# A change to a kernel

A Trainium2 kernel in Tile for eight cores. Each change is traced through the code before it is run; then its result is given, and at the end why.

## The inputs

From the reference program:

~~~python
kernel_name = 'mk_seq_postln_d1_jaxref_r4_702da6'
_drawn_inputs = setup_float32
def setup_float32(seed: int=0):
    np.random.seed(seed)
    _w = jnp.asarray
    def _L0_attn_setup():
        import jax, jax.numpy as jnp
        import numpy as np
        B, T, D = (4, 512, 256)
        def ste_sign(x):
            return jax.lax.stop_gradient(jnp.sign(x) - x) + x
        key = jax.random.key(0)
        kx, kq, kk, kv = jax.random.split(key, 4)
        return {'x': jax.random.normal(kx, (B, T, D), dtype=jnp.float32), 'bv_q': jax.random.normal(kq, (D,), dtype=jnp.float32) * 0.02, 'bv_k': jax.random.normal(kk, (D,), dtype=jnp.float32) * 0.02, 'bv_v': jax.random.normal(kv, (D,), dtype=jnp.float32) * 0.02}
    _L0_attn_in = _L0_attn_setup()
    def _L0_ffn_setup():
        import math
        import jax, jax.numpy as jnp
        import numpy as np
        CAPACITY_FACTOR = 1.25
        key = jax.random.key(0)
        ks = jax.random.split(key, 5)
        B, S, H, F, E = (4, 1024, 256, 256, 32)
        scale_in = 1.0 / math.sqrt(H)
        scale_mid = 1.0 / math.sqrt(F)
        return {'x': jax.random.normal(ks[0], (B, S, H), dtype=jnp.float32), 'w_router': jax.random.normal(ks[1], (H, E), dtype=jnp.float32) * scale_in, 'w_gate': jax.random.normal(ks[2], (E, H, F), dtype=jnp.float32) * scale_in, 'w_up': jax.random.normal(ks[3], (E, H, F), dtype=jnp.float32) * scale_in, 'w_down': jax.random.normal(ks[4], (E, F, H), dtype=jnp.float32) * scale_mid}
    _L0_ffn_in = _L0_ffn_setup()
    _d = {'L0_attn_x': _L0_attn_in['x'], 'L0_attn_bv_q': _L0_attn_in['bv_q'], 'L0_attn_bv_k': _L0_attn_in['bv_k'], 'L0_attn_bv_v': _L0_attn_in['bv_v'], 'L0_ffn_w_router': _L0_ffn_in['w_router'], 'L0_ffn_w_gate': _L0_ffn_in['w_gate'], 'L0_ffn_w_up': _L0_ffn_in['w_up'], 'L0_ffn_w_down': _L0_ffn_in['w_down']}
    _x0 = _d['L0_attn_x']
    _d['L0_attn_x'] = jax.random.normal(jax.random.fold_in(jax.random.key(0), 1), (4, 2048, 256), dtype=_x0.dtype)
    del _x0
    return _d
def setup_float32(seed=0):
    import zlib
    import numpy as np
    out = dict(_drawn_inputs(seed))
    spreads = {}
    factors = {}
    for name, (base, spread) in spreads.items():
        noise = np.random.default_rng([zlib.crc32(name.encode()), seed]).standard_normal(out[name].shape)
        drawn = base * np.exp(spread * noise) if base else spread * noise
        out[name] = jnp.asarray(drawn.astype(out[name].dtype))
    for name, factor in factors.items():
        out[name] = (out[name] * factor).astype(out[name].dtype)
    return out
def setup_inputs():
    return {k: jnp.asarray(v).astype(jnp.bfloat16) for k, v in setup_float32(0).items()}
~~~

## The kernel

This version passes the check below.

~~~python
from concourse import mybir
from concourse.libnrt import PhysicalAddress, get_dma_mask_from_physical, logical_to_physical_core_id
import concourse.bass as bass
G = [list(range(8))]
BF = mybir.dt.bfloat16
F16 = mybir.dt.float16
F32 = mybir.dt.float32
I32 = mybir.dt.int32
U32 = mybir.dt.uint32
ALU = mybir.AluOpType
AF = mybir.ActivationFunctionType
ET = mybir.EngineType
AX = mybir.AxisListType
EPS = 1e-5
MAGIC = 1.5 * 2.0**23
TINY = 2.0**-126
W = 64
NX = 7
NS = 512
NG = 2
ARMS = 512
CAP = 320.0
def input_shard_spec():
    return {"L0_attn_x": (("core_a", "core_b"), None, None)}
def kernel(tc, ins, outs):
    nc = tc.nc
    out = outs[0]
    x = ins["L0_attn_x"]
    bvq, bvk, bvv = ins["L0_attn_bv_q"], ins["L0_attn_bv_k"], ins["L0_attn_bv_v"]
    wr_d = ins["L0_ffn_w_router"]
    with (
        tc.sbuf_pool(name="keep", bufs=1) as keep,
        tc.psum_pool(name="ps", bufs=1) as ps,
    ):
        def bank_y(shape, dt, name):
            return ps.tile(shape, dt, name=name, tag="y", bufs=4)
        def bank_s(shape, dt, name):
            return ps.tile(shape, dt, name=name, tag="s", bufs=3)
        def bank_m(shape, dt, name):
            return ps.tile(shape, dt, name=name, tag="m", bufs=1)
        def kt(shape, dt, name):
            return keep.tile(shape, dt, name=name)
        wts = kt([128, 3, 32, 2, 256], BF, "wts")
        hb = kt([128, 8, 256], BF, "hb")
        logit = kt([128, 8, 32], F32, "logit")
        og = kt([128, 8, 2, 32], BF, "og")
        mx = kt([128, 8, 8], F32, "mx")
        mi = kt([128, 8, 8], U32, "mi")
        pk = kt([128, 40], F32, "pk")
        gpk = kt([128, 8, 40], F32, "gpk")
        slot = kt([128, 8], F32, "slot")
        ident = kt([128, 128], BF, "ident")
        identf = kt([16, 16], F32, "identf")
        ones = kt([128, 128], BF, "ones")
        ustr = kt([128, 128], BF, "ustr")
        usib = kt([128, 128], BF, "usib")
        dif = kt([128, 128], F32, "dif")
        maskb = kt([128, 192], BF, "maskb")
        mval = kt([128, 192], F32, "mval")
        iot8 = kt([128, 8], F32, "iot8")
        iotp = kt([128, 8], F32, "iotp")
        iot8h = kt([128, 8], F32, "iot8h")
        iote = kt([128, 32], F32, "iote")
        ioteu = kt([128, 32], U32, "ioteu")
        pidc = kt([128, 1], F32, "pidc")
        pc = kt([128, 1], F32, "pc")
        bc = kt([128, 1], F32, "bc")
        wcol = kt([128, 1], F32, "wcol")
        wc2 = kt([128, 1], F32, "wc2")
        sp = kt([128, 4], F32, "sp")
        io16 = kt([128, NS], F16, "io16")
        zero32 = kt([128, 32], F32, "zero32")
        wr = kt([128, 2, 32], BF, "wr")
        cq = kt([128, 2], F32, "cq")
        bvec = kt([128, 2, 2], BF, "bvec")
        bvb = kt([128, 256], BF, "bvb")
        early_cm = tc.sbuf_pool(name="early", bufs=1)
        early = early_cm.__enter__()
        xs = early.tile([128, 16, 256], BF, name="xs")
        vv = early.tile([128, 16, 256], BF, name="vv")
        st = early.tile([128, 2, 2048], BF, name="st")
        qt = early.tile([128, 2, 1024], BF, name="qt")
        xq = early.tile([128, 8, 256], BF, name="xq")
        man = tc.manual_schedule(engines={ET.PE, ET.Activation, ET.DVE, ET.Pool})
        man.__enter__()
        nc.vector.memset(ones[:], 1.0)
        warm = kt([128, 1], F32, "warm")
        nc.vector.memset(warm[:], 0.0)
        nc.scalar.activation(warm[:], warm[:], AF.Sigmoid)
        nc.gpsimd.iota(dif[:], pattern=[[1, 128]], base=0, channel_multiplier=-1, allow_small_or_imprecise_dtypes=True)
        nc.vector.tensor_scalar(ident[:], dif[:], 0.0, None, op0=ALU.is_equal)
        nc.scalar.dma_start(out=bvb[:], in_=bvv[:].rearrange("(o d) -> o d", o=1).to_broadcast([128, 256]))
        nc.scalar.dma_start(out=bvec[:, 0], in_=bvq[:].rearrange("(h p) -> p h", p=128))
        nc.scalar.dma_start(out=bvec[:, 1], in_=bvk[:].rearrange("(h p) -> p h", p=128))
        for c in range(4):
            nc.sync.dma_start(
                out=xs[:, 4 * c : 4 * c + 4],
                in_=x[0, 512 * c : 512 * c + 512].rearrange("(k p) d -> p k d", p=128),
            )
        nc.scalar.dma_start(out=wr[:], in_=wr_d[:].rearrange("(h p) e -> p h e", p=128))
        pid = nc.partition_id()
        par = pid & 1
        nc.scalar.dma_start(
            out=xq[:],
            in_=x[0].rearrange("(j a two) d -> two a j d", two=2, a=128)[bass.ds(par, 1)].rearrange("o a j d -> (o a) j d"),
        )
        for e4 in range(8):
            for m, nm in enumerate(("L0_ffn_w_gate", "L0_ffn_w_up", "L0_ffn_w_down")):
                nc.sync.dma_start(
                    out=wts[:, m, 4 * e4 : 4 * e4 + 4],
                    in_=ins[nm][4 * e4 : 4 * e4 + 4].rearrange("e (c p) f -> p e c f", p=128),
                )
        wu = bank_m([128, 128], F32, "wu")
        for _ in range(36):
            nc.tensor.matmul(wu[:], ones[:], ones[:], start=True, stop=True)
        def iota(t, pattern, mult, base=0):
            nc.gpsimd.iota(t, pattern=pattern, base=base, channel_multiplier=mult, allow_small_or_imprecise_dtypes=True)
        def sign_inplace(o, i):
            nc.vector.tensor_scalar(o, i, -TINY, TINY, op0=ALU.max, op1=ALU.min)
            nc.vector.tensor_scalar(o, o, 1.0 / TINY, None, op0=ALU.mult)
        sgs, tps = {}, {}
        def prep_sign(c):
            sgs[c] = early.tile([128, 4, 256], BF, name="sg", bufs=2)
            sign_inplace(sgs[c][:], xs[:, 4 * c : 4 * c + 4])
        def prep_tr(c):
            tps[c] = [bank_s([128, 4, 128], BF, "tp") for _ in range(2)]
            for h in range(2):
                for k in range(4):
                    nc.tensor.transpose(tps[c][h][:, k], sgs[c][:, k, 128 * h : 128 * h + 128], ident[:])
                o = st[:, h, 512 * c : 512 * c + 512]
                i = tps[c][h][:].rearrange("p k t -> p (k t)")
                if h == 0:
                    nc.scalar.copy(o, i)
                else:
                    nc.vector.tensor_copy(o, i)
        def prep_q(c):
            for h in range(2):
                nc.vector.tensor_scalar(
                    qt[:, h, 256 * c : 256 * c + 256],
                    st[:, h, 512 * c : 512 * c + 512].rearrange("p (i two) -> p two i", two=2)[:, bass.ds(par, 1)].rearrange("p o i -> p (o i)"),
                    cq[:, h : h + 1],
                    None,
                    op0=ALU.mult,
                )
        def prep_v(c):
            for k in range(4):
                nc.gpsimd.tensor_tensor(vv[:, 4 * c + k], xs[:, 4 * c + k], bvb[:], op=ALU.mult)
        prep_sign(0)
        prep_sign(1)
        sign_inplace(bvec[:], bvec[:])
        nc.vector.tensor_tensor(cq[:], bvec[:, 0], bvec[:, 1], op=ALU.mult)
        sign_inplace(bvb[:], bvb[:])
        iota(iot8[:], [[1, 8]], 0)
        iota(iotp[:], [[0, 4], [1, 2]], 0)
        iota(mval[:], [[2, 192]], -1, base=-128)
        nc.vector.tensor_copy(pidc[:], iot8[:, bass.ds(pid, 1)])
        nc.vector.tensor_copy(pc[:], iotp[:, bass.ds(pid, 1)])
        nc.vector.tensor_scalar(mval[:], mval[:], pc[:], 0.0, op0=ALU.add, op1=ALU.is_lt)
        nc.vector.tensor_scalar(maskb[:], mval[:], -30000.0, None, op0=ALU.mult)
        prep_tr(0)
        prep_q(0)
        prep_tr(1)
        prep_q(1)
        prep_v(0)
        prep_v(1)
        nc.vector.memset(zero32[:], 0.0)
        iota(iote[:], [[1, 32]], 0)
        iota(ioteu[:], [[1, 32]], 0)
        iota(wcol[:], [[1, 1]], 1)
        iota(io16[:], [[1, NS]], 0)
        iota(sp[:], [[128, 4]], 1)
        iota(iot8h[:], [[1, 4], [0, 2]], 0)
        nc.vector.tensor_scalar(ustr[:], dif[:], 0.0, None, op0=ALU.is_gt)
        nc.vector.tensor_scalar(identf[:], dif[0:16, 0:16], 0.0, None, op0=ALU.is_equal)
        nc.vector.tensor_scalar(bc[:], pidc[:], pc[:], 0.5, op0=ALU.subtract, op1=ALU.mult)
        nc.vector.tensor_scalar(usib[:], dif[:], pc[:], 0.0, op0=ALU.add, op1=ALU.is_gt)
        nc.vector.tensor_scalar(wc2[:], wcol[:], -float(W), -float(W + NS), op0=ALU.mult, op1=ALU.add)
        def rstd(mv, n, eps, name, eng=nc.gpsimd):
            v = keep.tile([128, n], F32, name=name + "v", bufs=2)
            t = keep.tile([128, n], F32, name=name + "t", bufs=2)
            y = keep.tile([128, n], F32, name=name + "y", bufs=2)
            nb = keep.tile([128, n], F32, name=name + "b", bufs=2)
            eng.tensor_scalar(v[:], mv[:, :, 1], eps, None, op0=ALU.add)
            eng.tensor_scalar(y[:].bitcast(I32), v[:].bitcast(I32), -0.5, 1597463007.0, op0=ALU.mult, op1=ALU.add)
            if eng is nc.gpsimd:
                eng.tensor_scalar(v[:], v[:], -0.5, None, op0=ALU.mult)
            for _ in range(3):
                eng.tensor_tensor(t[:], y[:], y[:], op=ALU.mult)
                if eng is nc.gpsimd:
                    eng.tensor_tensor(t[:], t[:], v[:], op=ALU.mult)
                    eng.tensor_scalar(t[:], t[:], 1.5, None, op0=ALU.add)
                    eng.tensor_tensor(y[:], t[:], y[:], op=ALU.mult)
                else:
                    eng.scalar_tensor_tensor(t[:], t[:], -0.5, v[:], op0=ALU.mult, op1=ALU.mult)
                    eng.scalar_tensor_tensor(y[:], t[:], 1.5, y[:], op0=ALU.add, op1=ALU.mult)
            if eng is nc.gpsimd:
                eng.tensor_tensor(nb[:], mv[:, :, 0], y[:], op=ALU.mult)
                eng.tensor_scalar(nb[:], nb[:], -1.0, None, op0=ALU.mult)
            else:
                eng.scalar_tensor_tensor(nb[:], mv[:, :, 0], -1.0, y[:], op0=ALU.mult, op1=ALU.mult)
            return y, nb
        def stats(src, mv):
            stt = keep.tile([128, 6], F32, name="bst", bufs=4)
            nc.vector.bn_stats(stt[:], src)
            nc.vector.bn_aggr(mv, stt[:])
        yts = {}
        mvs = {}
        ats = {}
        def qk(g, kb):
            base = 4 * g
            j0 = max(kb // 2, base)
            diag = kb // 2 >= base
            at = early.tile([128, 512], BF, name="at", bufs=4)
            n = 128 * (base + 4 - j0)
            q0 = 128 * j0
            sc = bank_s([128, 512], F32, "sc")
            for h in range(2):
                nc.tensor.matmul(
                    sc[:, 0:n], st[:, h, 128 * kb : 128 * kb + 128], qt[:, h, q0 : q0 + n],
                    start=h == 0, stop=(h == 1 and not diag),
                )
            if diag:
                m0 = 64 if kb % 2 == 0 else 0
                nc.tensor.matmul(sc[:, 0:128], ident[:], maskb[:, m0 : m0 + 128], start=False, stop=True)
            nc.scalar.activation(at[:, 0:n], sc[:, 0:n], AF.Sigmoid, scale=0.25)
            ats[g, kb] = at
        def av(g, kb):
            base = 4 * g
            j0 = max(kb // 2, base)
            if kb == 0:
                yts[g] = [bank_y([128, 2, 256], F32, "yacc") for _ in range(2)]
                mvs[g] = keep.tile([128, 4, 2], F32, name="mv1", bufs=2)
            yt, at = yts[g], ats[g, kb]
            for j in range(j0, base + 4):
                y = yt[(j - base) // 2]
                nc.tensor.matmul(
                    y[:, j % 2], at[:, 128 * (j - j0) : 128 * (j - j0) + 128], vv[:, kb],
                    start=kb == 0 and j % 2 == 0, stop=False, skip_group_check=True,
                )
                if kb == 2 * j + 1:
                    nc.tensor.matmul(y[:, j % 2], ident[:], xq[:, j], start=False, stop=True, skip_group_check=True)
            if kb % 4 == 3 and kb // 2 > base:
                for jj in range(2):
                    stats(yt[(kb // 2 - base) // 2][:, jj], mvs[g][:, kb // 2 - base - 1 + jj])
        nos, ois, exs, xts, pts, yTs = {}, {}, {}, {}, {}, {}
        def route(g):
            base = 4 * g
            js = slice(base, base + 4)
            rs, nb = rstd(mvs[g], 4, EPS, "r1")
            yield
            yield
            yield
            yield
            for jj in range(4):
                j = base + jj
                if jj % 2 == 0:
                    nc.scalar.activation(hb[:, j], yts[g][jj // 2][:, jj % 2], AF.Identity, scale=rs[:, jj : jj + 1], bias=nb[:, jj : jj + 1])
                else:
                    nc.vector.tensor_scalar(hb[:, j], yts[g][jj // 2][:, jj % 2], rs[:, jj : jj + 1], nb[:, jj : jj + 1], op0=ALU.mult, op1=ALU.add)
            yield
            tpb = bank_m([128, 4, 2, 128], BF, "tpb")
            for jj in range(4):
                for h in range(2):
                    nc.tensor.transpose(tpb[:, jj, h], hb[:, base + jj, 128 * h : 128 * h + 128], ident[:])
            ht = keep.tile([128, 4, 2, 128], BF, name="ht", bufs=1)
            nc.vector.tensor_copy(ht[:, 0:2], tpb[:, 0:2])
            nc.scalar.copy(ht[:, 2:4], tpb[:, 2:4])
            yield
            yield
            lg = bank_m([128, 4, 32], F32, "lg")
            for jj in range(4):
                for h in range(2):
                    nc.tensor.matmul(lg[:, jj], ht[:, jj, h], wr[:, h], start=h == 0, stop=h == 1)
            nc.vector.tensor_copy(logit[:, js], lg[:])
            yield
            for j in range(base, base + 4):
                nc.vector.max(mx[:, j], logit[:, j])
            for j in range(base, base + 4):
                nc.vector.max_index(mi[:, j], mx[:, j], logit[:, j])
            ib = ioteu[:].rearrange("p (o e) -> p o e", o=1).to_broadcast([128, 4, 32])
            mb = mi[:, js, 0:1].to_broadcast([128, 4, 32])
            nc.vector.tensor_tensor(og[:, js, 0], ib, mb, op=ALU.is_equal)
            nc.vector.tensor_tensor(og[:, js, 1], ib, mb, op=ALU.is_gt)
            yield
            yield
            rk = bank_m([128, 5, 2, 32], F32, "rk")
            for jj in range(4):
                j = base + jj
                nc.tensor.matmul(rk[:, 4], ones[:], og[:, j], start=jj == 0, stop=jj == 3, skip_group_check=True)
                nc.tensor.matmul(
                    rk[:, 0:4, 0], ones[:], og[:, j : j + 1, 1].to_broadcast([128, 4, 32]), start=False, stop=False, skip_group_check=True
                )
                if jj < 3:
                    nc.tensor.matmul(
                        rk[:, jj + 1 : 4, 0], ones[:], og[:, j : j + 1, 0].to_broadcast([128, 3 - jj, 32]), start=False, stop=False,
                        skip_group_check=True,
                    )
            nc.tensor.matmul(rk[:, 0:4, 0], ustr[:], og[:, js, 0], start=False, stop=True, skip_group_check=True)
            prod = keep.tile([128, 4, 32], F32, name="prod", bufs=2)
            nc.vector.tensor_tensor(prod[:], rk[:, 0:4, 0], og[:, js, 0], op=ALU.mult)
            nos[g] = no = keep.tile([128, 2, 32], F32, name=f"no{g}")
            nc.vector.tensor_copy(no[:], rk[:, 4])
            nc.vector.tensor_reduce(slot[:, js], prod[:], axis=AX.X, op=ALU.add)
            ois[g] = oi = keep.tile([1, 32], I32, name=f"oi{g}")
            nc.vector.tensor_copy(oi[:], no[0:1, 1])
            yield
        def dispatch(g):
            base = 4 * g
            xt = keep.tile([128, 2, NS + W], BF, name=f"xt{g}")
            nc.gpsimd.memset(xt[:, :, NS:], 0.0)
            pjs = []
            for jj in range(4):
                pj = keep.tile([128, NS], BF, name="pj", bufs=4)
                nc.vector.tensor_scalar(pj[:], io16[:], slot[:, base + jj : base + jj + 1], None, op0=ALU.is_equal)
                pjs.append(pj)
                if jj % 2:
                    yield
            xp = [bank_y([128, 512], F32, "xp") for _ in range(2)]
            for jj in range(4):
                for h in range(2):
                    nc.tensor.matmul(xp[h][:], hb[:, base + jj, 128 * h : 128 * h + 128], pjs[jj][:], start=jj == 0, stop=jj == 3)
            nc.vector.tensor_copy(xt[:, 0, 0:NS], xp[0][:])
            nc.scalar.copy(xt[:, 1, 0:NS], xp[1][:])
            xts[g] = xt
            yield
        def extras(g):
            no = nos[g]
            def col(name):
                return keep.tile([128, 32], F32, name=name, bufs=2)
            cnt, off = no[:, 0], no[:, 1]
            t0, nx, ei, ee, s0, s1, vvv = (col(n) for n in ("t0", "nx", "ei", "ee", "s0", "s1", "vvv"))
            es = keep.tile([128, 2], F32, name="es", bufs=2)
            nc.vector.tensor_scalar(t0[:], cnt, 1.0 / W, -(W + 1.0) / (2.0 * W), op0=ALU.mult, op1=ALU.add)
            nc.vector.tensor_scalar(t0[:], t0[:], MAGIC, None, op0=ALU.add)
            yield
            nc.vector.tensor_scalar(nx[:], t0[:], MAGIC, 0.0, op0=ALU.subtract, op1=ALU.max)
            nc.vector.tensor_tensor_scan(ei[:], nx[:], zero32[:], 0.0, op0=ALU.add, op1=ALU.add)
            yield
            nc.vector.tensor_tensor(ee[:], ei[:], nx[:], op=ALU.subtract)
            nc.vector.tensor_scalar(s0[:], ee[:], wcol[:], None, op0=ALU.is_le)
            yield
            nc.vector.scalar_tensor_tensor(s1[:], ei[:], wcol[:], s0[:], op0=ALU.is_gt, op1=ALU.mult)
            nc.vector.scalar_tensor_tensor(t0[:], s1[:], 1.0, iote[:], op0=ALU.mult, op1=ALU.mult, accum_out=es[:, 0:1])
            yield
            nc.vector.tensor_tensor(vvv[:], cnt, off, op=ALU.add)
            nc.vector.scalar_tensor_tensor(vvv[:], ee[:], float(W), vvv[:], op0=ALU.mult, op1=ALU.add)
            yield
            nc.vector.scalar_tensor_tensor(t0[:], vvv[:], wc2[:], s1[:], op0=ALU.add, op1=ALU.mult, accum_out=es[:, 1:2])
            nc.vector.tensor_scalar(es[:, 1:2], es[:, 1:2], float(NS), None, op0=ALU.add)
            yield
            yield
            yield
            yield
            exi = []
            for q in range(2):
                exp_ = bank_m([1, 16], F32, "exp")
                nc.tensor.matmul(exp_[:], es[0:16, q : q + 1], identf[:], start=True, stop=True)
                ex = keep.tile([1, 16], I32, name=f"ex{q}{g}")
                nc.vector.tensor_copy(ex[:], exp_[:])
                exi.append(ex)
            exs[g] = exi
        def unsort_prep(g):
            base = 4 * g
            js = slice(base, base + 4)
            hl = keep.tile([128, 2, 4], BF, name="hl", bufs=2)
            nc.vector.tensor_copy(hl[:, 0], slot[:, js])
            nc.vector.tensor_tensor(hl[:, 1], slot[:, js], hl[:, 0], op=ALU.subtract)
            yield
            yield
            srow = keep.tile([128, NS], F16, name="srow", bufs=1)
            sr = bank_m([128, 4, 128], F32, "sr")
            for k in range(4):
                for q in range(2):
                    nc.tensor.matmul(
                        sr[:, k], hl[:, q, k : k + 1].to_broadcast([128, 128]), ident[:], start=q == 0, stop=q == 1
                    )
            nc.scalar.copy(srow[:], sr[:].rearrange("p a b -> p (a b)"))
            pt = keep.tile([128, 4, NS], BF, name=f"pt{g}")
            for k in range(4):
                yield
                nc.vector.tensor_scalar(pt[:, k], srow[:], sp[:, k : k + 1], None, op0=ALU.is_equal)
            pts[g] = pt
        why = "window starts are prefix sums of token counts, at most 512; experts are at most 31"
        def gate_up(xt, pair):
            m = len(pair)
            gp = bank_s([128, 2, 4, W], F32, "gp")
            for s, (w, o) in enumerate(pair):
                for k in range(2):
                    for f in range(4):
                        nc.tensor.matmul(
                            gp[:, s, f], w[:, f // 2, k, (f % 2) * 128 : (f % 2) * 128 + 128],
                            xt[:, k, bass.ds(o, W)], start=k == 0 and f == 0 and s == 0, stop=k == 1 and f == 3 and s == m - 1,
                            skip_group_check=True,
                        )
            sl = keep.tile([128, 2, 2, W], BF, name="sl", bufs=3)
            hm = keep.tile([128, 2, 2, W], BF, name="hm", bufs=3)
            nc.scalar.activation(sl[:, 0:m], gp[:, 0:m, 0:2], AF.Silu)
            nc.vector.tensor_tensor(hm[:, 0:m], sl[:, 0:m], gp[:, 0:m, 2:4], op=ALU.mult)
            return hm
        def down(yT, pair, hm):
            yp = bank_y([128, 2, 2, W], F32, "yp")
            for s, (w, o) in enumerate(pair):
                for hh in range(2):
                    for k in range(2):
                        nc.tensor.matmul(
                            yp[:, s, hh], w[:, 2, k, 128 * hh : 128 * hh + 128], hm[:, s, k],
                            start=k == 0, stop=k == 1,
                        )
            for s, (w, o) in enumerate(pair):
                nc.scalar.copy(yT[:, :, bass.ds(o, W)], yp[:, s])
        def ffn(g):
            xt, oi = xts[g], ois[g]
            yTs[g] = yT = keep.tile([128, 2, NS + W], BF, name=f"yT{g}")
            pend = []
            fetched = []
            def step(pair):
                pend.append((pair, gate_up(xt, pair)))
                if len(pend) > 2:
                    p, hm = pend.pop(0)
                    down(yT, p, hm)
            ws = [keep.tile([128, 3, 2, 256], BF, name="wx", bufs=NX) for _ in range(NX)]
            def fetch():
                es_ = nc.values_load_multi_w_load_instructions(
                    exs[g][0][0:1, 0:NX], engines=[ET.SP], min_val=0, max_val=31, skip_runtime_bounds_check_because=why
                )[1]
                for i in range(NX):
                    for m, nm in enumerate(("L0_ffn_w_gate", "L0_ffn_w_up", "L0_ffn_w_down")):
                        nc.sync.dma_start(
                            out=ws[i][:, m], in_=ins[nm][bass.ds(es_[i], 1)].rearrange("o (c p) f -> p (o c) f", p=128)
                        )
            for grp in range(4):
                _, os_ = nc.values_load_multi_w_load_instructions(
                    oi[0:1, 8 * grp : 8 * grp + 8], engines=[ET.PE, ET.Activation], min_val=0, max_val=NS,
                    skip_runtime_bounds_check_because=why,
                )
                for q in range(4):
                    step([(wts[:, :, 8 * grp + 2 * q + i], os_[2 * q + i]) for i in range(2)])
                    if g in exs and not fetched:
                        fetched.append(1)
                        fetch()
                    yield
            assert fetched
            _, os_ = nc.values_load_multi_w_load_instructions(
                exs[g][1][0:1, 0:NX], engines=[ET.PE, ET.Activation], min_val=0, max_val=NS,
                skip_runtime_bounds_check_because=why,
            )
            for q in range((NX + 1) // 2):
                step([(ws[i], os_[i]) for i in range(2 * q, min(NX, 2 * q + 2))])
                yield
            for p, hm in pend:
                down(yT, p, hm)
            yield
        ga = kt([128, 8], F32, "ga")
        gate_ = [None]
        def gates():
            dl = late.tile([128, 8, 32], F32, name="dl")
            nc.vector.tensor_tensor(dl[:], logit[:], mx[:, :, 0:1].to_broadcast([128, 8, 32]), op=ALU.subtract)
            yield
            nc.scalar.activation(dl[:], dl[:], AF.Exp)
            yield
            zs = late.tile([128, 8], F32, name="zs")
            nc.vector.tensor_reduce(zs[:], dl[:], axis=AX.X, op=ALU.add)
            gate = late.tile([128, 8], F32, name="gate")
            nc.vector.reciprocal(gate[:], zs[:])
            nc.vector.tensor_scalar(gate[:], gate[:], 0.5, None, op0=ALU.mult)
            gate_[0] = gate
        def exchange():
            nc.vector.tensor_tensor(pk[:, 8:40], nos[0][:, 0], nos[1][:, 0], op=ALU.add)
            nc.vector.tensor_copy(pk[:, 0:8], mi[:, :, 0])
            with tc.collective(replica_groups=G, shared_outs=[gpk[:]], sems=1) as cc:
                (r1,) = cc.sems
                inc = cc.remote_dma_broadcast_einops(gpk[:], pk[:], remote_sem=r1, repeat="R p f -> S p R f")
                cc.wait_inc(r1, inc, acquire=[gpk[:]])
        def capacity():
            gate = gate_[0]
            same = late.tile([128, 8], F32, name="same")
            bef = late.tile([128, 8], F32, name="bef")
            odd = late.tile([128, 8], F32, name="odd")
            nc.vector.tensor_scalar(bef[:], iot8h[:], bc[:], None, op0=ALU.is_lt)
            nc.vector.tensor_scalar(same[:], iot8h[:], bc[:], None, op0=ALU.is_equal)
            nc.vector.tensor_scalar(odd[:], iot8[:], pidc[:], None, op0=ALU.not_equal)
            nc.vector.tensor_tensor(same[:], same[:], odd[:], op=ALU.mult)
            tb = late.tile([128, 32, 8], F32, name="tb")
            cb = late.tile([128, 32], F32, name="cb")
            nc.vector.tensor_tensor(
                tb[:], gpk[:, :, 8:40].rearrange("p r e -> p e r"), bef[:].rearrange("p (o r) -> p o r", o=1).to_broadcast([128, 32, 8]), op=ALU.mult
            )
            nc.vector.tensor_reduce(cb[:], tb[:], axis=AX.X, op=ALU.add)
            ts_ = late.tile([128, 8, 8], F32, name="ts")
            sidx = late.tile([128, 8, 1], F32, name="sidx")
            nc.vector.tensor_tensor(
                ts_[:], gpk[:, :, 0:8].rearrange("p r j -> p j r"), same[:].rearrange("p (o r) -> p o r", o=1).to_broadcast([128, 8, 8]), op=ALU.mult
            )
            nc.vector.tensor_reduce(sidx[:, :, 0], ts_[:], axis=AX.X, op=ALU.add)
            yield
            ohs = late.tile([128, 8, 32], BF, name="ohs")
            nc.vector.tensor_tensor(
                ohs[:], iote[:].rearrange("p (o e) -> p o e", o=1).to_broadcast([128, 8, 32]), sidx[:].to_broadcast([128, 8, 32]), op=ALU.is_equal
            )
            yield
            yield
            r2 = bank_m([128, 8, 32], F32, "r2")
            nc.tensor.matmul(r2[:], ustr[:], og[:, :, 0], start=True, stop=False, skip_group_check=True)
            nc.tensor.matmul(r2[:], usib[:], ohs[:], start=False, stop=False, skip_group_check=True)
            for j in range(7):
                for q, o_ in enumerate((og[:, j : j + 1, 0], ohs[:, j : j + 1])):
                    nc.tensor.matmul(
                        r2[:, j + 1 :], ones[:], o_.to_broadcast([128, 7 - j, 32]), start=False, stop=(j == 6 and q == 1),
                        skip_group_check=True,
                    )
            yield
            pr8 = late.tile([128, 8, 32], F32, name="pr8")
            nc.vector.tensor_tensor(
                pr8[:], r2[:], cb[:].rearrange("p (o e) -> p o e", o=1).to_broadcast([128, 8, 32]), op=ALU.add
            )
            nc.vector.tensor_tensor(pr8[:], pr8[:], og[:, :, 0], op=ALU.mult)
            pos = late.tile([128, 8], F32, name="pos")
            nc.vector.tensor_reduce(pos[:], pr8[:], axis=AX.X, op=ALU.add)
            nc.vector.scalar_tensor_tensor(ga[:], pos[:], CAP, gate[:], op0=ALU.is_lt, op1=ALU.mult)
        def finish(g):
            while g not in pts:
                yield
            yT, pt = yTs[g], pts[g]
            base = 4 * g
            ys = late.tile([128, 4, 256], BF, name="ys", bufs=1)
            tq = bank_m([128, 4, 2, 128], BF, "tq")
            for k in range(4):
                for h in range(2):
                    nc.tensor.transpose(tq[:, k, h], yT[:, h, 128 * k : 128 * k + 128], ident[:])
            nc.vector.tensor_copy(ys[:, 0:2], tq[:, 0:2].rearrange("p k h t -> p k (h t)"))
            nc.scalar.copy(ys[:, 2:4], tq[:, 2:4].rearrange("p k h t -> p k (h t)"))
            yield
            yield
            z = late.tile([128, 4, 256], F32, name="z", bufs=1)
            mv = late.tile([128, 4, 2], F32, name="mv2", bufs=2)
            fin = [keep.tile([128, 2, 256], BF, name=f"fin{g}{pr}") for pr in range(2)]
            def norm(t0, n, eng):
                rs, nb = rstd(mv[:, t0 : t0 + n], n, EPS / 4, "r2", eng)
                for t in range(t0, t0 + n):
                    sc, bi = rs[:, t - t0 : t - t0 + 1], nb[:, t - t0 : t - t0 + 1]
                    o = fin[t // 2][:, t % 2]
                    if g == 0:
                        nc.gpsimd.tensor_scalar(o, z[:, t], sc, bi, op0=ALU.mult, op1=ALU.add)
                    elif t % 2:
                        nc.scalar.activation(o, z[:, t], AF.Identity, scale=sc, bias=bi)
                    else:
                        nc.vector.tensor_scalar(o, z[:, t], sc, bi, op0=ALU.mult, op1=ALU.add)
            for t in range(4):
                j = base + t
                zp = bank_y([128, 256], F32, "zp")
                for k in range(4):
                    nc.tensor.matmul(zp[:], pt[:, k, 128 * t : 128 * t + 128], ys[:, k], start=k == 0, stop=k == 3)
                nc.vector.scalar_tensor_tensor(z[:, t], zp[:], ga[:, j : j + 1], hb[:, j], op0=ALU.mult, op1=ALU.add)
                yield
                stats(z[:, t], mv[:, t])
                yield
                if g and t % 2:
                    norm(t - 1, 2, nc.vector)
                    send(2 * g + t // 2, fin[t // 2])
            if g == 0:
                norm(0, 4, nc.gpsimd)
                for pr in range(2):
                    send(pr, fin[pr])
        ags = []
        def send(pc_, fin):
            ag = ags[pc_]
            for arm in tc.SwitchCoreId([ET.Pool], n=ARMS):
                rank, root = arm.logical % 8, arm.logical - arm.logical % 8
                phys = [logical_to_physical_core_id(root + r, arm.node_id_4, trn_type="TRN2") for r in range(8)]
                assert phys[rank] == arm.pa.phys
                if rank == 0:
                    if pc_ == 0:
                        cc.wait_entry_barrier(synchronizes=[a[:] for a in ags])
                    n = sum(bin(get_dma_mask_from_physical(p, phys[0])).count("1") for p in phys[1:])
                    cc.wait_inc(cc.sems[pc_], n, acquire=[ag[:]])
                else:
                    to = PhysicalAddress.from_phys(phys[0])
                    cc.remote_dma(
                        ag[:, rank - 1], fin[:], remote_sem=cc.sems[pc_], pid=to.pnc, routing_id=arm.pa.rid,
                        dma_engine_mask=get_dma_mask_from_physical(phys[rank], phys[0]),
                    )
            for r in range(8):
                nc.sync.dma_start(
                    out=out[r // 2, 512 * pc_ : 512 * pc_ + 512].rearrange("(j a two) d -> two a j d", two=2, a=128)[r % 2],
                    in_=ag[:, r - 1] if r else fin[:],
                )
        def chain(*gens):
            for gen in gens:
                yield from gen
        def call(f, *a):
            f(*a)
            yield
        items = [(0, kb) for kb in range(8)] + [(1, kb) for kb in range(16)]
        later = {1: (prep_sign, 2), 2: (prep_tr, 2), 3: (prep_sign, 3), 4: (prep_tr, 3)}
        def both(*gens):
            gens = list(gens)
            while gens:
                for gen in list(gens):
                    if next(gen, gens) is gens:
                        gens.remove(gen)
                yield
        side = iter(())
        for n in range(len(items) + 2):
            if n < len(items):
                qk(*items[n])
            if n >= 2:
                av(*items[n - 2])
                if items[n - 2] == (0, 7):
                    side = chain(route(0), both(dispatch(0), extras(0)))
            if n in later:
                f, c = later[n]
                f(c)
                if f is prep_tr:
                    prep_v(c)
                    prep_q(c)
            if n > 10:
                next(side, None)
        early_cm.__exit__(None, None, None)
        late_cm = tc.sbuf_pool(name="late", bufs=1)
        late = late_cm.__enter__()
        for i in range(4):
            ag = late.tile([128, 7, 2, 256], BF, name=f"ag{i}")
            ags.append(ag)
        while 0 not in xts:
            next(side)
        side = both(side, chain(route(1), call(exchange), both(gates(), chain(dispatch(1), extras(1))), unsort_prep(0), unsort_prep(1)))
        for n, _ in enumerate(ffn(0)):
            next(side, None)
            if 7 <= n < 15:
                a = ags[(n - 7) // 2][:].rearrange("p r j d -> p (r j d)")
                nc.gpsimd.memset(a[:, 1792 * (n % 2) : 1792 * (n % 2) + 1792], 0.0)
        while 1 not in xts:
            next(side)
        ccm = tc.collective(replica_groups=G, shared_outs=[a[:] for a in ags], sems=4)
        cc = ccm.__enter__()
        side = both(side, chain(capacity(), finish(0)))
        for _ in ffn(1):
            next(side, None)
        for _ in side:
            pass
        for _ in finish(1):
            pass
        ccm.__exit__(None, None, None)
        man.__exit__(None, None, None)
        late_cm.__exit__(None, None, None)
~~~

## The check

Each version is built for the chip and then run in the instruction-level simulator with its race detector on. The run must end, and the outputs must be finite and agree with the reference within bounds. A version can fail by a data race, a semaphore race, a deadlock, NaN or inf, wrong values, a read of memory that it has not written, or a refusal by the build. The simulator fills memory that was never written with NaN and refuses most reads of bytes that still belong to an earlier tile. Tile gives a tile its slot at its first write; tiles of one tag take their slots in the order in which the code first writes them, while other ready work may be reordered; a deadlock over slots is found when the kernel is built. The race detector takes semaphore waits and drains, with what follows from them, as order. Queue order serves between TensorE's matmuls and transposes, except in the row-tile case below; on another engine it does not order a compute instruction's write after an earlier compute instruction's read, whatever the distance. It also counts as data races, when nothing orders them, two engines on one PSUM bank and 32-partition quadrant, reads included; two matmuls from different row tiles of one tiling mode into one bank and quadrant; and two Pool instructions in which different Q7 cores both read or both write the same 16 partitions, the cores being counted from each operand's start partition. A wait on an engine's compute instruction covers its earlier compute instructions. Most reads of SBUF or PSUM bytes last written under another tensor's name are refused, padding included.

## Change 1, to the kernel above

~~~diff
--- before.py
+++ after.py
@@ -86,6 +86,8 @@
         nc.vector.memset(ones[:], 1.0)
         warm = kt([128, 1], F32, "warm")
         nc.vector.memset(warm[:], 0.0)
+        epsc = kt([128, 1], F32, "epsc")
+        nc.vector.memset(epsc[:], EPS / 4)
         nc.scalar.activation(warm[:], warm[:], AF.Sigmoid)
         nc.gpsimd.iota(dif[:], pattern=[[1, 128]], base=0, channel_multiplier=-1, allow_small_or_imprecise_dtypes=True)
         nc.vector.tensor_scalar(ident[:], dif[:], 0.0, None, op0=ALU.is_equal)
@@ -247,13 +249,11 @@
             base = 4 * g
             js = slice(base, base + 4)
             rs, nb = rstd(mvs[g], 4, EPS, "r1")
-            yield
-            yield
-            yield
-            yield
+            for _ in range(4 if g == 0 else 6):
+                yield
             for jj in range(4):
                 j = base + jj
-                if jj % 2 == 0:
+                if jj < 2:
                     nc.scalar.activation(hb[:, j], yts[g][jj // 2][:, jj % 2], AF.Identity, scale=rs[:, jj : jj + 1], bias=nb[:, jj : jj + 1])
                 else:
                     nc.vector.tensor_scalar(hb[:, j], yts[g][jj // 2][:, jj % 2], rs[:, jj : jj + 1], nb[:, jj : jj + 1], op0=ALU.mult, op1=ALU.add)
@@ -508,7 +508,6 @@
                         r2[:, j + 1 :], ones[:], o_.to_broadcast([128, 7 - j, 32]), start=False, stop=(j == 6 and q == 1),
                         skip_group_check=True,
                     )
-            yield
             pr8 = late.tile([128, 8, 32], F32, name="pr8")
             nc.vector.tensor_tensor(
                 pr8[:], r2[:], cb[:].rearrange("p (o e) -> p o e", o=1).to_broadcast([128, 8, 32]), op=ALU.add
@@ -523,44 +522,50 @@
             yT, pt = yTs[g], pts[g]
             base = 4 * g
             ys = late.tile([128, 4, 256], BF, name="ys", bufs=1)
-            tq = bank_m([128, 4, 2, 128], BF, "tq")
-            for k in range(4):
-                for h in range(2):
-                    nc.tensor.transpose(tq[:, k, h], yT[:, h, 128 * k : 128 * k + 128], ident[:])
-            nc.vector.tensor_copy(ys[:, 0:2], tq[:, 0:2].rearrange("p k h t -> p k (h t)"))
-            nc.scalar.copy(ys[:, 2:4], tq[:, 2:4].rearrange("p k h t -> p k (h t)"))
-            yield
-            yield
-            z = late.tile([128, 4, 256], F32, name="z", bufs=1)
+            for h2 in range(2):
+                tq = bank_m([128, 2, 2, 128], BF, "tq") if h2 == 0 else bank_s([128, 2, 2, 128], BF, "tq")
+                for k in range(2):
+                    for h in range(2):
+                        nc.tensor.transpose(tq[:, k, h], yT[:, h, 128 * (2 * h2 + k) : 128 * (2 * h2 + k) + 128], ident[:])
+                o, i = ys[:, 2 * h2 : 2 * h2 + 2], tq[:].rearrange("p k h t -> p k (h t)")
+                if h2 == 0:
+                    nc.vector.tensor_copy(o, i)
+                else:
+                    nc.scalar.copy(o, i)
+            yield
+            yield
+            z = late.tile([128, 4, 256], F32, name="z", bufs=2)
             mv = late.tile([128, 4, 2], F32, name="mv2", bufs=2)
             fin = [keep.tile([128, 2, 256], BF, name=f"fin{g}{pr}") for pr in range(2)]
-            def norm(t0, n, eng):
-                rs, nb = rstd(mv[:, t0 : t0 + n], n, EPS / 4, "r2", eng)
-                for t in range(t0, t0 + n):
-                    sc, bi = rs[:, t - t0 : t - t0 + 1], nb[:, t - t0 : t - t0 + 1]
-                    o = fin[t // 2][:, t % 2]
-                    if g == 0:
-                        nc.gpsimd.tensor_scalar(o, z[:, t], sc, bi, op0=ALU.mult, op1=ALU.add)
-                    elif t % 2:
-                        nc.scalar.activation(o, z[:, t], AF.Identity, scale=sc, bias=bi)
-                    else:
-                        nc.vector.tensor_scalar(o, z[:, t], sc, bi, op0=ALU.mult, op1=ALU.add)
-            for t in range(4):
-                j = base + t
+            def back(t):
                 zp = bank_y([128, 256], F32, "zp")
                 for k in range(4):
                     nc.tensor.matmul(zp[:], pt[:, k, 128 * t : 128 * t + 128], ys[:, k], start=k == 0, stop=k == 3)
-                nc.vector.scalar_tensor_tensor(z[:, t], zp[:], ga[:, j : j + 1], hb[:, j], op0=ALU.mult, op1=ALU.add)
-                yield
-                stats(z[:, t], mv[:, t])
-                yield
-                if g and t % 2:
-                    norm(t - 1, 2, nc.vector)
-                    send(2 * g + t // 2, fin[t // 2])
+                nc.vector.scalar_tensor_tensor(z[:, t], zp[:], ga[:, base + t : base + t + 1], hb[:, base + t], op0=ALU.mult, op1=ALU.add)
             if g == 0:
-                norm(0, 4, nc.gpsimd)
-                for pr in range(2):
-                    send(pr, fin[pr])
+                for t in range(4):
+                    back(t)
+                    yield
+                    stats(z[:, t], mv[:, t])
+                    yield
+                rs, nb = rstd(mv, 4, EPS / 4, "r2")
+                for t in range(4):
+                    nc.gpsimd.tensor_scalar(fin[t // 2][:, t % 2], z[:, t], rs[:, t : t + 1], nb[:, t : t + 1], op0=ALU.mult, op1=ALU.add)
+                    if t % 2:
+                        send(t // 2, fin[t // 2])
+            else:
+                sd = late.tile([128, 4], F32, name="sd")
+                nb = late.tile([128, 4], F32, name="nb")
+                for t in range(4):
+                    back(t)
+                    stats(z[:, t], mv[:, t])
+                    c = slice(t, t + 1)
+                    nc.scalar.activation(sd[:, c], mv[:, t, 1:2], AF.Sqrt, bias=epsc[:])
+                    nc.vector.reciprocal(sd[:, c], sd[:, c])
+                    nc.vector.scalar_tensor_tensor(nb[:, c], mv[:, t, 0:1], -1.0, sd[:, c], op0=ALU.mult, op1=ALU.mult)
+                    nc.scalar.activation(fin[t // 2][:, t % 2], z[:, t], AF.Identity, scale=sd[:, c], bias=nb[:, c])
+                    if t % 2:
+                        send(2 + t // 2, fin[t // 2])
         ags = []
         def send(pc_, fin):
             ag = ags[pc_]
@@ -623,7 +628,15 @@
             ags.append(ag)
         while 0 not in xts:
             next(side)
-        side = both(side, chain(route(1), call(exchange), both(gates(), chain(dispatch(1), extras(1))), unsort_prep(0), unsort_prep(1)))
+        def after(n, gen):
+            for _ in range(n):
+                yield
+            yield from gen
+        side = both(
+            side,
+            chain(route(1), call(exchange), both(gates(), chain(dispatch(1), extras(1)))),
+            after(9, unsort_prep(0)),
+        )
         for n, _ in enumerate(ffn(0)):
             next(side, None)
             if 7 <= n < 15:
@@ -633,11 +646,12 @@
             next(side)
         ccm = tc.collective(replica_groups=G, shared_outs=[a[:] for a in ags], sems=4)
         cc = ccm.__enter__()
-        side = both(side, chain(capacity(), finish(0)))
+        side = both(side, after(1, chain(capacity(), finish(0))), after(2, unsort_prep(1)))
         for _ in ffn(1):
             next(side, None)
         for _ in side:
             pass
+        nc.scalar.activation(warm[:], warm[:], AF.Sqrt)
         for _ in finish(1):
             pass
         ccm.__exit__(None, None, None)
~~~

### Trace

1. The hunks, in order.
- `epsc`: new [128,1] F32 tile in `keep`, written once by a DVE memset.
- `route`: g=0 keeps 4 yields and g=1 gets 6. ACT now reads `yts[g][0]` (jj 0, 1) and DVE reads `yts[g][1]`.
- `capacity`: the yield between the `r2` matmuls and their DVE read goes.
- `finish`: `tq` is split in two, one in tag "m" and one in tag "s". `z` goes to bufs=2. g=0 normalises on Pool with a send after each pair. g=1 has no yields and uses ACT Sqrt plus DVE reciprocal, with new late tiles `sd` and `nb`.
- `after(n, gen)`: `unsort_prep(0)` starts 9 steps in, `capacity` 1 step into ffn(1), and `unsort_prep(1)` moves to 2 steps into ffn(1).
- A Sqrt on `warm` is added before `finish(1)`.

2. `epsc`. `nc.vector.memset(epsc[:], EPS / 4)` writes all 128 partitions at the start. The only reader is the Sqrt's `bias=epsc[:]`, a [128,1] pointer operand, a form of bias that the Trainium skill's ScalarE page gives. `warm` holds sigmoid(0)=0.5 when the added Sqrt reads it. Both reads are of written, non-negative data.

3. `route` operands. ACT reads one yacc tile (one bank) and DVE the other, so the two engines no longer share a bank there. `rs` and `nb` are complete 4-column tiles. Each `hb[:, j]` is still written exactly once.

4. Does the longer wait in route(1) starve tag "y" (bufs=4)? The g=1 accumulators hold two slots until their reads. In ffn(0), `if len(pend) > 2` makes the first `down` at n=2, and the side step at n=6 now does the `hb` reads (formerly n=4). So `yp` tiles of n=2 to 6 precede the release, against n=2 to 4 before. The other two slots were taken by `xp`, whose readers in dispatch(0) are already emitted. Each `yp` is read by `nc.scalar.copy(yT...)` in the same `down`, so two slots recycle. A strict four-slot ring would already have blocked the first `yp` behind a later ACT read in the passing code, so allocation comes from free slots. No cycle forms.

5. Side steps in ffn(0), which yields 16+4+1=21 times. Route(1) has 6+1+2+1+2+1=13 yields. `exchange` runs on step 14, after `nos[1]` and `mi` exist. Steps 15 to 17 run gates and dispatch(1). At step 17 gates sets `gate_[0]` just before dispatch sets `xts[1]`. Extras(1) takes steps 18 to 21 and needs ten in all, so `exs[1]` appears at ffn(1)'s sixth side step. That is before the sixteenth check of `if g in exs and not fetched`, so `assert fetched` holds. Extras(0) is not delayed, so ffn(0)'s fetch is unaffected.

6. `unsort_prep(0)`: step 10 writes `hl`, step 12 runs `sr`, and `pts[0]` is set at step 16, inside ffn(0). `unsort_prep(1)` runs in ffn(1) or in the drain `for _ in side`, so `pts[1]` exists before `finish(1)`. `srow` has bufs=1, but its first tile's last reader is emitted at step 16, long before the second tile. The final `finish(1)` loop cannot spin on `while g not in pts`.

7. Tag "m", bufs=1, is where interleaving could deadlock: a tile still to be read after another "m" tile is written. `tpb`, `lg`, `rk`, `exp` and `sr` each have their last read before the next yield. `r2` formerly crossed a yield, and `unsort_prep(1)` now runs beside it and writes `sr`. The removed yield puts `nc.vector.tensor_tensor(pr8[:], r2[:], ...)` in the same step, so `sr` comes wholly before or after. `tq` also has no yield between write and read. The suspicion closes on the removed yield.

8. Split `tq`. Each half is [128,2,2,128] BF = 1024 bytes, within one bank. Every transpose writes 128 contiguous 2-byte elements from a 4-byte boundary, so the PSUM page's pairing rule for narrow transposes is kept. Half 0 is read by DVE and half 1 by ACT, in different banks. The "s" half lies between `gp` tiles, each read in its own step. The next `gp` opens with a start matmul that clears the bits, so no stale accumulation follows. `ys[:, 0:2]` and `ys[:, 2:4]` are both written before `back` reads `ys[:, k]`.

9. Capacity and finish(0). `after(1, ...)` starts capacity on side step 2, `r2` and `ga` fall on step 5, and finish(0) begins there. `yTs[0]` is complete, since `pend` was drained in ffn(0). Back/stats pairs run to about step 15, when rstd and the sends happen. `gpk` was acquired in `exchange`. The ag memsets (n=7 to 14) precede the opening of `ccm`.

10. Sends for g=0. t=0, 1 fill `fin00`, then `send(0)`; t=2, 3 fill `fin01`, then `send(1)`. The Pool writes after `send(0)` go to another tile than its DMA reads. `pc_ == 0` is still the first send, so rank 0's `wait_entry_barrier` precedes every `wait_inc`. Semaphore indices 0 to 3 are used once each, with unchanged counts. g=1 sends 2 and 3.

11. finish(1) arithmetic: sd=sqrt(var+EPS/4), reciprocal, nb=-mean·rstd, fin=z·rstd+nb. This equals the Newton result. Variance is non-negative and the bias positive, so there is no NaN. The skill's measured sqrt error of tens of ULP vanishes in bf16. Cross-engine ACT→DVE→ACT column dependencies on `sd` and `nb` are Tile's to order. `rstd(mv, 4, ...)` indexes a [128,4,2] tile as `mvs[g]` was indexed. Python scope is sound: `send` and `late` exist at call time and finish remains a generator.

12. Space, per partition with 32-byte padding. keep: `wts` 98304, `wx` 21504, `pt` 8192, `xt` 4608, `yT` 4608, `hb` 4096, `pj` 4096, `fin` 4096, `sl`+`hm` 3072, `ht` 2048, extras columns with `es` 1856, `gpk`+`pk` 1440, and `logit`, `og`, `io16`, `prod`, `srow` at 1024 each = 5120, subtotal 163040. The rest comes to 6464: `mx`/`mi` 512; the five matrices and `identf` with the masks 2752; `bvb` 512; `no`/`oi` 768; `ex` 256; rstd tiles 512; `iote`/`ioteu`/`zero32`/`wr` 512; small columns 640. keep is 169504.
late: `ag` 28672, `z` 8192, `ys` 2048, `dl`/`tb`/`pr8` 3072, `ohs` 512, `ts` 256, `cb` 128, columns `zs`, `gate`, `same`, `bef`, `odd`, `sidx`, `pos` 224, `mv2` 64, `sd`/`nb` 64 = 43232.
Total is 212736, against 208 KiB = 212992. It fits by 256 bytes. keep+early is 169504+40960=210464. The SBUF page calls the limit approximate, so a builder reservation above 256 bytes would refuse it; no printed line shows one.

13. Forecast. No ordering or value fault was found. The riskiest new overlap, `sr` against `r2` in the single "m" bank, is closed by the `pr8` read now emitted directly after the matmuls. The residual risk is the SBUF total, a refusal (H) if the usable limit is slightly below 208 KiB. A pass is expected.

Verdict before the run: it passes the check (chance of passing: 77 in 100).

### Result

The version passed the check.

## Why change 1 passed

A near version deadlocked:

~~~text
concourse.bass_interp.DeadlockException: Deadlock detected!
Tile sr_1861 (needed by I-1862, InstMatmult from kernel.py::374) is waiting for a slot of tag 'm' of pool 'ps' (bufs=1); all of that tag's slots are held by r2_1843.
If the tiles on a line above must be live at the same time, raise bufs= for their tag or give some of them another tag.
Core 0, ins I-1863, InstMatmult from kernel.py::374 deadlocked waiting for instruction I-1862, InstMatmult from kernel.py::374 to start in instruction I-1863
Core 0, ins I-1864, InstMatmult from kernel.py::374 deadlocked waiting for instruction I-1863, InstMatmult from kernel.py::374 to start in instruction I-1864
[cut]
~~~

From that version to this one:

~~~diff
--- before.py
+++ after.py
@@ -509,5 +509,4 @@
                         skip_group_check=True,
                     )
-            yield
             pr8 = late.tile([128, 8, 32], F32, name="pr8")
             nc.vector.tensor_tensor(
~~~

The easiest place to break was tag "m", which has `bufs=1`, in ffn(1). The change moves `unsort_prep(1)` beside `capacity()`, so the two generators take turns. `capacity()` writes `r2 = bank_m(...)` with matmuls, and its last reader is `nc.vector.tensor_tensor(pr8[:], r2[:], ...)`. `unsort_prep(1)` writes `sr = bank_m(...)`.

The near version keeps a `yield` between the `r2` matmuls and the `pr8` read. In that gap the other generator emits the `sr` matmuls. The message says so: `sr_1861` waits for a slot of tag 'm', held by `r2_1843`. The release of `r2` needs the `pr8` read, which the code writes only after the `sr` matmuls and after the next ffn(1) step. That step puts `gp` matmuls on PE behind `sr`, and on DVE, ahead of `pr8`, the `hm` product that reads `gp`. Likely `manual_schedule`, which covers PE and DVE, keeps that order, so the wait closes on itself.

With the `yield` gone, the `pr8` read is emitted in the same step as the matmuls, so `r2` is fully used before any other "m" tile is first written. The other "m" tiles that are read, `tpb`, `lg`, `rk`, `exp`, `sr` and `tq`, are likewise written and read with no `yield` between. The rule comes from the check's statement of slots, the message and the order that `manual_schedule` likely keeps: one slot, and no second tile of the tag between a tile's write and its last read if that read waits for work behind the second tile's write.

On a chip. No chip run of this version is shown, and a pass in the simulator leaves that open.

The trace in hindsight. The forecast was right, and step 7 decided it: it named the removed `yield` and the `sr` against `r2` overlap that the near run shows. Step 5 stands: gates and dispatch(1) start together at step 15, dispatch(1) sets `xts[1]` at step 17, and extras(1) begins at step 18. Step 1 is loose in "g=1 has no yields": only the new branch has none, and the two `yield` lines after the `tq` copies still run in `finish(1)`. Step 12 undercounts: with its own padding the small tiles of `keep` (fifteen single ones, and `mv1`, `bst` and `hl` with their bufs) take 736 bytes, not 640, so the margin under its limit is 160 bytes, not 256. Its sum also rests on an assumed limit; the pass settles that the tiles fit, not its figure.

To carry over. When generators that share a `bufs=1` PSUM tag are newly interleaved, check that each tile's last read is emitted before the next `yield` after its first write.
